# A change to a kernel

A Trainium2 kernel in raw Bass. Each change is traced through the code before it is run; then its result is given, and at the end why.

## The inputs

From the reference program:

~~~python
kernel_name = 'mk_adaln_ffn_d1_seqx_r2_f14d94'
~~~

The reference program's inputs, by name, type and shape:

~~~text
x: float32 [4, 1024, 1024]
fside_BxSxS_0: float32 [4, 1024, 1024]
cond_512: float32 [4, 256]
L0_cond_w: float32 [1024]
L0_cond_u: float32 [1024]
L0_ffn_W1: float32 [4096, 1024]
L0_ffn_W2: float32 [1024, 4096]
~~~

## The kernel

This version passes the check below. Parts that the changes do not touch are left out, as marked.

~~~python
from contextlib import ExitStack
import concourse.bass as bass
from concourse import mybir
P = 128
ALU = mybir.AluOpType
ACT = mybir.ActivationFunctionType
F16 = mybir.dt.float16
F32 = mybir.dt.float32
I8 = mybir.dt.int8
I16 = mybir.dt.int16
I32 = mybir.dt.int32
AX_X = mybir.AxisListType.X
# ... lines 13 to 18 left out
ACT_SCALE = 16.0
# ... lines 20 to 30 left out
def adaln_ffn_kernel(nc, x, fside, cond, w, u, w1, w2, out):
    B, HALVES, CT, _, T = x.shape
    TD = cond.shape[1]
    STEPS = w1.shape[0]
    DT = w2.shape[0]
    FT = w2.shape[2]
    FPS = FT // STEPS
    BLOCKS = B * HALVES
    TILES = BLOCKS * CT
    KH = CT // 2
    H = T // 2
# ... lines 42 to 45 left out
    PROD = 2 * KH * P
    LAST = STEPS - 1
    SPLIT = 4
    KH2 = 2 * SPLIT
    CHAIN = STEPS + 2
    END_CHECKS = DT * (BLOCKS - 2)
    assert DT == STEPS == CT == 8 and HALVES == 2 and FPS == 4 and CHUNK == FT * P
    with ExitStack() as ctx:
        def sb(name, shape, dt):
            return ctx.enter_context(nc.sbuf_tensor(name, shape, dt))
        def sem(name):
            return ctx.enter_context(nc.semaphore(name))
        w1_half = nc.dram_tensor("w1_half", [STEPS, P, CHUNK], F16).ap()
        w2_half = nc.dram_tensor("w2_half", [DT, P, CHUNK], F16).ap()
        w1s = nc.dram_tensor("w1s", [STEPS, P, 7, 2, KH * P], F16).ap()
        w1_full = w1.rearrange("s p j c m -> s p (j c m)")
        w2_full = w2.rearrange("s p f m -> s p (f m)")
# ... lines 63 to 67 left out
        wp_ring = w_ring[:, :, :].rearrange("p s (r f q m) -> p s r f q m", r=2, f=2, q=KH)
# ... lines 69 to 76 left out
        mo_flat = sb("mo", [P, 7 * KH * 2 * H], F16)
        mo = mo_flat[:, :].rearrange("p (o q a t) -> p o q a t", o=7, q=KH, a=2)
# ... lines 79 to 82 left out
        m_st = sb("m_st", [P, 3, 2, T], F32)
        m_quads = m_st[:, :, :, :].rearrange("p s k (h t) -> p s (k h) t", h=2)
        sp5 = sb("sp5", [P, 2, 2 * H], F32)
# ... lines 86 to 98 left out
        RAMP = sb("RAMP", [P, T], F32)
        q16 = sb("q16", [P, 2, FPS, T], I16)
        a32 = sb("a32", [P, FPS, T], F32)
        a_quads = a32[:, :, :].rearrange("p (k h) n -> p k h n", k=2)
        q_quads = q16[:, :, :, :].rearrange("p s (k h) (j t) -> p s k h j t", k=2, j=2)
        tt_flat = sb("tt", [P, 4 * T], F32)
        tt = tt_flat[:, 0:2 * T].rearrange("p (s t) -> p s t", s=4)
        tq = tt_flat[:, :].rearrange("p (o n) -> p o n", o=4)
        chk_full = tt_flat[:, 2 * T:4 * T]
        xy = sb("xy", [P, 4, T], F32)
        x_in, y_out = xy[:, 0:2, :], xy[:, 2:4, :]
        xy_quads = xy[:, :, :].rearrange("p c (i t) -> p c i t", i=2)
        w2_sums = [sp5[:, :, :].bitcast(F16).rearrange("p a n -> p (a n)"),
# ... lines 112 to 119 stand in the diff
        cond_sb = act[:, FT - 4:FT, :, :].bitcast(F32).rearrange("p f a t -> p (f a t)")[:, 0:B * TD].rearrange(
            "p (b t) -> p b t", b=B)
        u_sb = sb("u_sb", [P, CT], F32)
        ogain = sb("ogain", [P, B], F32)
        ogain_neg = sb("ogain_neg", [P, B], F32)
        ogain_gneg = sb("ogain_gneg", [P, B], F32)
        decay = sb("decay", [P, B, CT], F32)
        lndec = sb("lndec", [P, B, CT], F32)
        tail = sb("tail", [P, B, CT], F32)
        bonus = sb("bonus", [P, B, CT], F32)
        setup = m_st[:, 2, 1, :]
        gap = setup[:, 0:B * CT].rearrange("p (b c) -> p b c", b=B)
        e_sb, eu_sb, w_sb = (setup[:, 32 + CT * k:32 + CT * (k + 1)] for k in range(3))
# ... lines 133 to 148 left out
        y_end = [halves[7][:, 0, :], halves[2][:, 1, :]]
# ... lines 150 to 156 left out
        s_w1cast = [sem(f"s_w1cast{k}") for k in range(STEPS)]
        s_w2cast = [sem(f"s_w2cast{k}") for k in range(DT)]
        s_w1copy = [sem(f"s_w1copy{k}") for k in range(STEPS)]
# ... lines 160 to 201 left out
        s_mo = sem("s_mo")
# ... lines 203 to 215 left out
        s_p7 = sem("s_p7")
        s_seed = sem("s_seed")
        s_sp5 = sem("s_sp5")
        s_u4 = sem("s_u4")
        s_c22 = sem("s_c22")
        s_q11 = sem("s_q11")
        s_q12 = sem("s_q12")
        s_q21 = sem("s_q21")
        s_gelu = sem("s_gelu")
        s_ahi = sem("s_ahi")
        s_alo = sem("s_alo")
        s_y = sem("s_y")
        g_y = sem("g_y")
# ... lines 229 to 235 stand in the diff
        s_w2store = [sem(f"s_w2store{k}") for k in range(2)]
        s_gt = sem("s_gt")
        s_ghi = sem("s_ghi")
        s_glo = sem("s_glo")
        s_y11 = sem("s_y11")
        s_y12 = sem("s_y12")
        s_y21 = sem("s_y21")
        s_xcopy = sem("s_xcopy")
        s_acc = [sem(f"s_acc{k}") for k in range(4)]
        s_ev = sem("s_ev")
        s_yend = sem("s_yend")
        s_resend = sem("s_resend")
        s_vote = sem("s_vote")
# ... lines 249 to 254 left out
        def tile_of(g):
            n, t = g // CT, g % CT
            return n % BLOCKS // 2, n % 2 == 0, (t % 2) * KH + t // 2, CT * (n // 2) + t
        def unit(n, s):
            return STEPS * (n - 1) + s
# ... lines 260 to 263 left out
        def emptied(q, c):
# ... lines 265 to 267 left out
            return (s_q11, s_q12, s_q21)[c], STEPS * m + (r if r <= SPLIT else r - 2) + 1
        def lo_half(n, s, h):
            return 2 * s + h if n == 0 else 2 * STEPS + 2 * (STEPS - SPLIT) * (n - 1) + 2 * (s - SPLIT) + h
        def quad_unit(n, s):
            return SPLIT * (n - 1) + s
# ... lines 273 to 276 left out
        def q_at(s, k, h):
            return q_quads[:, s % 2, k, h, :, :] if s < SPLIT else q16[:, s % 2, 2 * k:2 * k + 2, H * h:H * h + H]
# ... lines 279 to 286 left out
        def quad(dram, e, c):
            return dram[4 * e + c // 2:4 * e + 4:2, :, H * (c % 2):H * (c % 2 + 1)].rearrange("i p t -> p i t")
        def event(e, c):
            return ((0, 0), (0, 3), (0, 1), (1, 0), (0, 2), (1, 3), (1, 1), (1, 2)).index((e, c))
        def added(n, i):
            return 4 * (n - 1) + i // 4
        def buffer_free(engine, n, i):
            if added(n, i) > 0:
                engine.wait_ge(s_acc[i % 4], 16 * added(n, i))
            elif i % 4 < 2:
                engine.wait_ge(s_res[i % 4], DT // 2)
            else:
                engine.wait_ge(s_store[i % 4 - 2], 16 * DT // 2)
        def quantised0(s, j):
            if s in (2, 3):
# ... lines 302 to 308 stand in the diff
            return (g // 2) % 3
        def y_half(d, h):
            return (2 * d + h if d > 1 else 2 * h + d) + 1
        def y_all(n, d):
            return y_half(d, 1) if n == 0 else 2 * DT + DT * (n - 1) + d + 1
        def w2_part(d, h):
            return w2_half[d].rearrange("p (h n) -> p h n", h=2)[:, h, :]
        def ring_chunks():
            for s in range(STEPS):
                for h in range(2):
                    g, pair = w1_pair(s, h)
                    yield (w1_half[g].rearrange("p (h n) -> p h n", h=2)[:, pair, :], SLOT, [(s_w1cast[g], 16)],
                           [(s_h0, FPS * s + 2 * h + 2), (s_wsum, 4 * (s + 1))])
# ... lines 322 to 327 left out
            ready = [(s_wstore[k], 16 * STEPS) for k in range(2)] + [(s_w1copy[t], 16 * 3) for t in range(STEPS)]
            ready_y = [(s_w2store[k], 16 * 4) for k in range(2)]
            for n in range(1, BLOCKS):
                flat = [w1s[s].rearrange("p r f q -> p (r f q)") for s in range(STEPS)]
# ... lines 332 to 370 left out
                for s in range(SPLIT + 2, STEPS):
# ... lines 372 to 376 left out
                yield h73(LAST)
                yield w2_part(1, 1), SLOT, [], [(s_y, y_all(n, 1))]
                yield h4(LAST)
# ... lines 380 to 383 left out
        def _(sp):
# ... lines 385 to 389 left out
            def ring_load(times=1):
                for _ in range(times):
                    i = loads[0]
                    if i == len(chunks):
                        return
                    loads[0] = i + 1
                    src, size, ready, _ = chunks[i]
                    for flag_of, count in ready:
                        sp.wait_ge(flag_of, count)
                    if i >= RING:
                        for flag_of, count in chunks[i - RING][3]:
                            sp.wait_ge(flag_of, count)
                    dst = w_ring[:, i % RING, 0:size]
                    if len(src.shape) == 3:
                        dst = dst.rearrange("p (i n) -> p i n", i=2)
                    sp.dma_start(dst, src).then_inc(s_ring[i % RING], 16)
# ... lines 406 to 417 left out
                sp.dma_start(R[:, g % 2, :], x[b, int(late), c]).then_inc(s_r[g % 2], 16)
            def residual(n, d):
                k, uses = d % 2, uses_of(n, d)
                if uses > 0:
                    sp.wait_ge(s_res[k], uses)
                sp.dma_start(x_in[:, k, :], x[n % BLOCKS // 2, 1 - n % 2, d]).then_inc(s_x[k], 16)
            def copy_x(n, i):
                sp.dma_start(out[n // 2, 1 - n % 2, 2 * i:2 * i + 2], x[n // 2, 1 - n % 2, 2 * i:2 * i + 2]).then_inc(s_xcopy, 16)
            def store(n, d):
                k = d % 2
                sp.wait_ge(s_res[k], uses_of(n, d) + 1)
                sp.dma_start(out[n % BLOCKS // 2, 1 - n % 2, d], y_out[:, k, :]).then_inc(s_store[k], 16)
# ... lines 430 to 452 stand in the diff
                    sp.dma_start(w1s[s][:, WP5 + 2 * r:WP5 + 2 * r + 2, :, :],
                                 wsum_out[2 * (s % 2) + r]).then_inc(s_wstore[s % 2], 16)
            def store_w2sums(k):
                for r in range(2):
                    sp.wait_ge(s_w2sum, 4 * k + 2 * r + 2)
                    sp.dma_start(w2s[k // 2][:, 2 * r:2 * r + 2, k % 2, :], w2_sums[r]).then_inc(s_w2store[r], 16)
            load_tile(0)
            load_tile(1)
            for t in range(2, CT):
                if t == 2:
                    for _ in range(2):
                        ring_load()
                if t == 3:
                    for _ in range(2):
                        ring_load()
                if t in (5, 6):
                    ring_load(2)
# ... lines 470 to 472 left out
            def ffn_first():
                g0 = CT
                for s in range(STEPS):
                    ring_load(2)
# ... lines 477 to 483 left out
                ring_load()
                store_w2sums(0)
                ring_load(3)
                for d in range(2, DT):
                    store(0, d - 2)
                    residual(0, d)
                    ring_load()
                    if d in (2, 4, 6):
                        store_w2sums(d // 2)
                    ring_load()
                    if d < 6:
                        load_tile(g0 + 3 + d)
            def ffn_block(n):
                nxt = n + 1 < BLOCKS
                g0, at = CT * (n + 1), DT * (n - 1)
                ring_load()
                if nxt:
                    load_tile(g0 + 1)
                ring_load()
                if n > 1:
                    load_check(at - 1)
                for s in range(1, SPLIT + 1):
                    ring_load(3)
                    if n == 1 and s == 1:
# ... lines 508 to 563 stand in the diff
            ffn_first()
            for n in range(1, BLOCKS):
                ffn_block(n)
            residual_end(BLOCKS - 1, DT - 1)
            store_end(BLOCKS - 1, DT - 1)
            for k in range(2):
                sp.wait_ge(s_store[k], 16 * (DT // 2 + 2 * k))
            for k in range(4):
                sp.wait_ge(s_acc[k], 16 * (added(BLOCKS - 1, 2 * DT) - k // 3))
            def general_block(m):
                n = BLOCKS + m
                for t in range(CT):
# ... lines 576 to 578 left out
                for t in range(STEPS + DT):
# ... lines 580 to 582 left out
                    elif t < STEPS + 2:
                        sp.wait_ge(g_h, FT * m + FPS * (t - 1))
                    else:
                        sp.wait_ge(g_y, DT * m + t - STEPS - 1)
                    src = w1_full[t] if t < STEPS else w2_full[t - STEPS]
                    sp.dma_start(w_gen[:, t % 2, :], src).then_inc(g_w[t % 2], 16)
                    if t >= STEPS + 2:
                        store(n, t - STEPS - 2)
                        residual(n, t - STEPS)
# ... lines 592 to 601 left out
        def _(pool):
            for s in range(STEPS):
                g = (0, 2, 1, 3, 4, 5, 6, 7)[s]
                pool.wait_ge(s_r[s % 2], 16 * (s // 2 + 1))
                pool.dma_start(w1_half[g], w1_full[g]).then_inc(s_w1cast[g], 16)
                if s % 2 == 1:
                    pool.dma_start(w2_half[s // 2], w2_full[s // 2]).then_inc(s_w2cast[s // 2], 16)
            for d in range(DT // 2, DT):
                pool.wait_ge(s_h0, FPS * (d - 1))
                pool.dma_start(w2_half[d], w2_full[d]).then_inc(s_w2cast[d], 16)
            for s in range(STEPS):
# ... lines 613 to 617 left out
            for n in range(1, BLOCKS):
                dram = out[n // 2, 1 - n % 2]
                pool.wait_ge(s_xcopy, 16 * 4 * n)
                for e, c in ((0, 0), (0, 3), (0, 1), (1, 0), (0, 2), (1, 3), (1, 1), (1, 2)):
# ... lines 622 to 626 left out
                    pool.dma_start(quad(dram, e, c), xy_quads[:, k, :, :], accum_op=ALU.add).then_inc(s_acc[k], 16)
                for k in range(4):
                    pool.wait_ge(s_acc[k], 16 * added(n, 8))
                for d in range(DT if n + 1 < BLOCKS else LAST):
                    pool.wait_ge(s_ev, DT * (n - 1) + d + 1)
                    pool.dma_start(dram[d], xy[:, d % 4, :], accum_op=ALU.add).then_inc(s_acc[d % 4], 16)
            for d in range(DT):
                pool.wait_ge(s_w2cast[d], 16)
            for s in range(STEPS):
                pool.wait_ge(s_w1copy[s], 16 * 3)
            for k in range(4):
                pool.wait_ge(s_acc[k], 16 * (added(BLOCKS - 1, 2 * DT) - k // 3))
        @block.tensor
        def _(pe):
# ... lines 641 to 646 left out
            def first_hidden():
# ... lines 648 to 655 left out
                for t in range(KH):
                    pe.wait_ge(s_mix, t + 1)
                    for s in range(2):
                        for j in range(FPS):
                            mm = tile_product(s, j, t, t == 0, t == KH - 1)
                            if t == KH - 1:
# ... lines 662 to 672 left out
                for s in range(2):
                    for j in range(FPS):
                        pe.wait_ge(s_reseed, FPS * s + j + 1)
                        for t in range(KH, CT - 2):
# ... lines 677 to 701 left out
            def product(dst, k, r, op, fresh, need=None):
                for f in range(2):
                    for q in range(KH):
                        if need is not None and f == 0:
                            pe.wait_ge(s_mo, need(q))
                        for p in range(2):
                            mm = pe.matmul(dst[:, f, :], wp_ring[:, k, r, f, q, :], mo[:, op, q, p, :],
                                           start=(fresh and f == 0 and q == 0 and p == 0),
                                           stop=(q == KH - 1 and p == 1), skip_group_check=True)
                return mm
            def bank_free(n, s, q):
                if q < 2:
                    pe.wait_ge(*quantised0(LAST, FPS - 1))
# ... lines 715 to 722 left out
            def products_15(n, s):
                q = hid(n, s)
                at, ready = 4 * (q % 2), 3 * KH * (n - 1)
# ... lines 726 to 755 left out
            def y_product(n, e, dst, k, op, fresh, units, stored):
                for i in range(2):
                    for s in units:
                        if e == 0 and i == 0:
                            pe.wait_ge(s_glo, 4 * quad_unit(n, s) + stored)
# ... lines 761 to 810 left out
            def output0(d, h):
                k, y = loaded(), d % 4
                if h == 0:
                    if d < 4:
                        pe.wait_ge(*quantised0(LAST - 1, FPS - 1))
                    else:
                        pe.wait_ge(s_res[d % 2], d // 2 - 1)
                for f in range(FT // 2):
                    s, j = (f % KH2 // 2, 2 * (f // KH2) + f % 2) if h == 0 else (SPLIT + f // FPS, f % FPS)
                    if d == 0 and f % 2 == 0:
                        pe.wait_ge(s_alo, lo_half(0, s, j // 2) + 1)
# ... lines 822 to 825 left out
            def output(n, d, k, units):
                if units[0] == SPLIT:
                    pe.wait_ge(*((emptied(hid(n, LAST - 1 + d // 4), (0, 2, None, 1)[d % 4])) if d % 4 != 2 else
                                 (s_sp5, hid(n, LAST - 1 + d // 4) + 1)))
                for s in units:
                    for j in range(FPS):
                        if d == 0 and j % 2 == 0:
                            pe.wait_ge(s_alo, lo_half(n, s, j // 2) + 1)
                        for p in range(2):
                            mm = pe.matmul(bank[d][:, :], w2_ring[:, k, FPS * (s - SPLIT) + j, :],
                                           act[:, act_at(n, s) + j, p, :],
                                           start=(s == SPLIT and j == 0 and p == 0),
                                           stop=(s == LAST and j == FPS - 1 and p == 1))
                if units[-1] == LAST:
                    mm.then_inc(s_y, 1)
            def output_end(n, d):
                k = loaded()
                pe.wait_ge(*emptied(hid(n, LAST), 1))
                pe.wait_ge(s_ev, DT * (n - 1) + 3)
                for c in range(2):
                    for s in range(SPLIT, STEPS):
                        for j in range(FPS):
                            for p in range(2):
                                mm = pe.matmul(y_end[c], w2_ring[:, k, FPS * (s - SPLIT) + j, :],
                                               act[:, act_at(n, s) + j, p, c * H:(c + 1) * H],
                                               start=(s == SPLIT and j == 0 and p == 0),
                                               stop=(s == LAST and j == FPS - 1 and p == 1))
                    mm.then_inc(s_yend if c == 0 else s_y, 1)
            first_hidden()
            for s in range(4, STEPS):
# ... lines 856 to 861 left out
            for n in range(1, BLOCKS):
# ... lines 863 to 882 left out
                for s in range(SPLIT + 2, STEPS):
# ... lines 884 to 889 left out
                products_73(n, LAST)
                held.append(loaded())
                output(n, 1, held[1], (4, 5))
                product_4(n, LAST)
# ... lines 894 to 898 left out
                for d in range(4, DT if n + 1 < BLOCKS else LAST):
                    output(n, d, loaded(), (4, 5, 6, 7))
            output_end(BLOCKS - 1, LAST)
            pe.wait_ge(s_vote, 13)
            pe.matmul(f_ps[0:1, 0:1], verdict[:, 0:1], ones, start=True, stop=True).then_inc(s_votes, 1)
            def general_block(m):
                n = BLOCKS + m
                pe.wait_ge(s_out, CT * (n + 1))
                for s in range(STEPS):
# ... lines 908 to 917 left out
                for d in range(DT):
                    pe.wait_ge(g_w[d % 2], 16 * (DT * m + STEPS // 2 + d // 2 + 1))
# ... lines 920 to 934 left out
        def _(act_e):
# ... lines 936 to 990 left out
            def mix_hi(g):
                act_e.wait_ge(s_out, g + 1)
                sc.activation(mix0[:, tile_of(g)[2], 0, :], m_st[:, m_slot(g), g % 2, :], ACT.Copy).then_inc(s_mixhi, 1)
            def operands_hi(n, q):
                g, at = CT * n + 2 * q, KH * (n - 1) + q
                slot = m_slot(g)
                act_e.wait_ge(s_out, g + 2)
                if n == 1:
                    act_e.wait_ge(s_h0, FT)
                    for k in range(2):
                        act_e.wait_ge(s_wstore[k], 16 * STEPS)
# ... lines 1002 to 1036 left out
            def quantise11(n, s):
# ... lines 1038 to 1042 left out
                if s == 1:
                    act_e.wait_ge(s_chk, DT * (n - 1))
                if s == SPLIT + 1 and n + 1 < BLOCKS:
                    act_e.wait_ge(s_chk, DT * (n - 1) + 2)
# ... lines 1047 to 1057 left out
            def gelu(n, s, h):
# ... lines 1059 to 1061 left out
                elif h == 0:
# ... lines 1063 to 1067 left out
                m, r = (n, s - 1) if s > 0 else (n - 1, LAST)
                if m > 0 and r < SPLIT:
                    act_e.wait_ge(s_glo, 4 * quad_unit(m, r) + 1 + h)
                elif m >= 0:
                    act_e.wait_ge(s_alo, lo_half(m, r, h) + 1)
                src = q23 if n == 0 and s in (2, 3) else q16
                sc.activation(a32[:, 2 * h:2 * h + 2, :], src[:, s % 2, 2 * h:2 * h + 2, :], ACT.Gelu_apprx_tanh,
                              scale=QSTEP).then_inc(s_gelu, 1)
            def act_hi(n, s, h):
                f = act_at(n, s) + 2 * h
                act_e.wait_ge(s_gelu, half_of(n, s, h) + 1)
                if n > 0 and s == SPLIT:
                    act_e.wait_ge(s_y, y_all(n - 1, LAST))
                if n > 0 and s > SPLIT:
                    act_e.wait_ge(s_p4, part_y(n, 1) + 1)
                sc.activation(act[:, f:f + 2, 0, :], a32[:, 2 * h:2 * h + 2, :], ACT.Copy,
                              scale=ACT_SCALE).then_inc(s_ahi, 1)
            def quads_hi_11(n, s):
                act_e.wait_ge(s_gelu, half_of(n, s, 0) + 1)
                act_e.wait_ge(s_y, y_all(n - 1, LAST))
# ... lines 1088 to 1092 left out
            def quads_hi_t(n, s):
                for r in range(2):
                    act_e.wait_ge(s_gt, 3 * quad_unit(n, s) + 1 + 2 * r)
                    sc.activation(ao_two(s, T1 + 2 * r, 0),
                                  tq[:, 2 * r:2 * r + 2, :].rearrange("p o (j t) -> p (o j) t", j=2), ACT.Copy, scale=QUAD_SCALE).then_inc(s_ghi, 1)
            def y_quad(n, e, c):
                i, q = event(e, c), part_y(n, e)
                act_e.wait_ge((s_p2, s_p3, s_p4)[c], q + 1)
                buffer_free(act_e, n, i)
                sc.activation(xy_quads[:, i % 4, :, :], halves[4 * (q % 2) + (0, 3, 1)[c]], ACT.Copy,
                              scale=1.0 / QUAD_SCALE).then_inc((s_y11, s_y12, s_y21)[c], 1)
            def output_out(n, *tiles):
                for d in tiles:
                    act_e.wait_ge(s_y, y_all(n, d))
                    buffer_free(act_e, n, DT + d)
# ... lines 1108 to 1119 stand in the diff
                if t + 1 < CT:
                    exps(t + 1, t)
                else:
                    for b in range(2 * FPS):
                        spill23_of(b)
                        reseed01(b)
                if t > 0:
                    mix_hi(t - 1)
                reciprocal(t, s_gate, t + 1)
                if t + 1 < CT:
                    gate_exp(t + 1)
                if t == KH:
                    for b in range(2 * FPS):
# ... lines 1133 to 1135 left out
            def hidden_block0(g0):
# ... lines 1137 to 1143 left out
                for s in range(4, STEPS):
# ... lines 1145 to 1159 left out
            def chained_block(n, nxt, g0, at):
                seed(hid(n, 0))
                spill_p5(hid(n, 0))
                if n > 1:
                    check_i8(at - 2)
                quantise11(n, 0)
                seed(hid(n, 1))
                spill_p5(hid(n, 1))
                if n > 1:
                    check_i8(at - 1)
                quantise12(n, 0)
                if nxt:
                    tile_group(g0 + 1)
                gelu(n, 0, 0)
                quantise11(n, 1)
                quads_hi_11(n, 0)
                for s in range(2, SPLIT + 1):
                    quantise21(n, s - 2)
                    gelu(n, s - 2, 1)
                    seed(hid(n, s))
                    quads_hi_2(n, s - 2)
                    spill_p5(hid(n, s))
                    quads_hi_t(n, s - 2)
                    quantise12(n, s - 1)
                    gelu(n, s - 1, 0)
# ... lines 1185 to 1191 stand in the diff
                quads_hi_t(n, SPLIT - 1)
                seed(part_y(n, 0))
                quantise12(n, SPLIT)
                gelu(n, SPLIT, 0)
                act_hi(n, SPLIT, 0)
                spill_p5(part_y(n, 0))
                if nxt:
                    tile_group_between(g0 + 2)
                quantise21(n, SPLIT)
                gelu(n, SPLIT, 1)
# ... lines 1202 to 1221 stand in the diff
                seed(hid(n, SPLIT + 2))
                spill_p5(hid(n, SPLIT + 2))
# ... lines 1224 to 1230 stand in the diff
                act_hi(n, SPLIT + 1, 0)
                quantise21(n, SPLIT + 1)
                gelu(n, SPLIT + 1, 1)
                seed(hid(n, LAST))
# ... lines 1235 to 1241 stand in the diff
                act_hi(n, SPLIT + 2, 0)
                quantise21(n, SPLIT + 2)
                gelu(n, SPLIT + 2, 1)
                act_hi(n, SPLIT + 2, 1)
# ... lines 1246 to 1252 stand in the diff
                quantise21(n, LAST)
                gelu(n, LAST, 1)
# ... lines 1255 to 1278 stand in the diff
                    output_out(n, 5)
                    if n + 2 < BLOCKS:
                        tile_group(g0 + CT)
                    operands_hi(n + 1, 3)
# ... lines 1283 to 1290 stand in the diff
            tile_group(CT + 4)
            operands_hi(1, 1)
            tile_group(CT + 5)
            tile_group(CT + 6)
            operands_hi(1, 2)
            tile_group(CT + 7)
            reciprocal(CT + 7, s_gate, CT + 8)
            operands_hi(1, 3)
            tile_group(2 * CT)
            for n in range(1, BLOCKS):
                chained_block(n, n + 1 < BLOCKS, CT * (n + 1), DT * (n - 1))
            def general_exps(g):
                b, late, c, pg = tile_of(g)
# ... lines 1304 to 1311 left out
            def general_block(m):
# ... lines 1313 to 1320 left out
                for s in range(STEPS):
# ... lines 1322 to 1337 left out
        def _(dve):
# ... lines 1339 to 1422 left out
            def mixed_out(g):
                scaled_out(g, ogain_neg, m_st[:, m_slot(g), g % 2, :])
# ... lines 1425 to 1483 left out
            def divide(g):
                newton(g, 0)
                newton(g, 1)
                mixed_out(g)
            def mix_lo(g):
                c = tile_of(g)[2]
                dve.wait_ge(s_mixhi, g + 1)
                v.tensor_tensor(mix0[:, c, 1, :], m_st[:, m_slot(g), g % 2, :], mix0[:, c, 0, :],
                                ALU.subtract).then_inc(s_mix, 1)
            def operand_sums(n, q):
                g, at = CT * n + 2 * q, KH * (n - 1) + q
                quad = m_quads[:, m_slot(g), :, :]
                dve.wait_ge(s_out, g + 2)
                if at > 0:
                    dve.wait_ge(s_mo, 3 * at)
                if n > 1 and q == 0:
                    dve.wait_ge(s_glo, 4 * quad_unit(n - 1, SPLIT))
# ... lines 1501 to 1505 left out
            def operands_lo(n, q):
                at = KH * (n - 1) + q
                quad = m_quads[:, m_slot(CT * n + 2 * q), :, :]
                dve.wait_ge(s_mohi, 3 * at + 1)
                v.tensor_tensor(mo[:, B11, q, 1, :], quad[:, 0, :], mo[:, B11, q, 0, :], ALU.subtract).then_inc(s_mo, 1)
                dve.wait_ge(s_mohi, 3 * at + 2)
                v.tensor_tensor(mo[:, B21:B22 + 1, q, 1, :], quad[:, 2:4, :], mo[:, B21:B22 + 1, q, 0, :],
                                ALU.subtract).then_inc(s_mo, 1)
                dve.wait_ge(s_mohi, 3 * at + 3)
                v.tensor_tensor(mo[:, T1:T4 + 1, q, 1, :], tt, mo[:, T1:T4 + 1, q, 0, :],
                                ALU.subtract).then_inc(s_mo, 1)
# ... lines 1517 to 1529 left out
            def weight_sums2(k):
# ... lines 1531 to 1534 left out
                if k == 0:
                    dve.wait_ge(s_wstore[1], 16 * STEPS)
                    dve.wait_ge(s_gelu, half_of(0, LAST - 1, 1) + 1)
# ... lines 1538 to 1556 left out
            def quantise22(n, s):
# ... lines 1558 to 1562 left out
                if s == 1:
                    dve.wait_ge(s_chk, DT * (n - 1))
# ... lines 1565 to 1584 left out
            def act_lo(n, s, h):
                i, f = lo_half(n, s, h), act_at(n, s) + 2 * h
                dve.wait_ge(s_ahi, i + 1)
                v.scalar_tensor_tensor(out=act[:, f:f + 2, 1, :], in0=a32[:, 2 * h:2 * h + 2, :], scalar=ACT_SCALE,
                                       in1=act[:, f:f + 2, 0, :], op0=ALU.mult, op1=ALU.subtract).then_inc(s_alo, 1)
            def quad_sums(n, s):
                k = quad_unit(n, s)
                dve.wait_ge(s_gelu, half_of(n, s, 1) + 1)
                if k > 0:
                    dve.wait_ge(s_glo, 4 * k)
                if s == 0:
                    dve.wait_ge(s_mo, 3 * KH * n)
                    dve.wait_ge(s_chk, DT * (n - 1))
# ... lines 1598 to 1602 left out
            def quads_lo_11(n, s):
                dve.wait_ge(s_ghi, 4 * quad_unit(n, s) + 1)
                v.scalar_tensor_tensor(out=ao[:, s, B11, :, 1, :], in0=a_quads[:, 0, 0, :].rearrange("p (j t) -> p j t", j=2), scalar=QUAD_SCALE,
                                       in1=ao[:, s, B11, :, 0, :], op0=ALU.mult, op1=ALU.subtract).then_inc(s_glo, 1)
            def quads_lo_2(n, s):
                dve.wait_ge(s_ghi, 4 * quad_unit(n, s) + 2)
                v.scalar_tensor_tensor(out=ao_two(s, B21, 1), in0=a_quads[:, 1, :, :].rearrange("p h (j t) -> p (h j) t", j=2),
                                       scalar=QUAD_SCALE, in1=ao_two(s, B21, 0), op0=ALU.mult, op1=ALU.subtract).then_inc(s_glo, 1)
            def quads_lo_t(n, s, r):
                k = quad_unit(n, s)
                dve.wait_ge(s_ghi, 4 * k + 3 + r)
                dve.wait_ge(s_gt, 3 * k + 1 + 2 * r)
                v.scalar_tensor_tensor(out=ao_two(s, T1 + 2 * r, 1),
                                       in0=tq[:, 2 * r:2 * r + 2, :].rearrange("p o (j t) -> p (o j) t", j=2),
                                       scalar=QUAD_SCALE, in1=ao_two(s, T1 + 2 * r, 0),
                                       op0=ALU.mult, op1=ALU.subtract).then_inc(s_glo, 1)
            def result(n, d, ps, s_done, count, scale):
                k, uses = d % 2, uses_of(n, d)
                dve.wait_ge(s_done, count)
                dve.wait_ge(s_x[k], 16 * (uses + 1))
                if uses > 0:
                    dve.wait_ge(s_store[k], 16 * (uses + (k if n >= BLOCKS else 0)))
                v.scalar_tensor_tensor(out=y_out[:, k, :], in0=ps[:, :], scalar=scale, in1=x_in[:, k, :],
                                       op0=ALU.mult, op1=ALU.add).then_inc(s_res[k], 1)
            def result_end(n, d):
# ... lines 1628 to 1637 stand in the diff
            def check(at):
                full, small = check_buffers(at)
                dve.wait_ge(s_chki8, at + 1)
                v.scalar_tensor_tensor(out=full, in0=small, scalar=1.0 / W_SCALE, in1=full,
                                       op0=ALU.mult, op1=ALU.not_equal, accum_out=bad[:, at:at + 1]).then_inc(s_chk, 1)
            factors()
            for t in range(CT):
                for p in range(4):
                    if t == 0 and p == 1:
                        series()
                    part(p, t)
                    if p == 3 and t > 0:
                        mix_lo(t - 1)
            divide(CT - 1)
# ... lines 1652 to 1691 left out
            def convert(n, q):
                operand_sums(n, q)
                operands_lo(n, q)
            def output_block0(g0):
                weight_sums2(0)
                convert(1, 0)
# ... lines 1698 to 1707 left out
                convert(1, 1)
# ... lines 1709 to 1720 left out
                convert(1, 2)
# ... lines 1722 to 1728 left out
                divide(g0 + 7)
                convert(1, 3)
# ... lines 1731 to 1733 left out
            def chained_block(n, nxt, g0, at):
# ... lines 1735 to 1739 left out
                if n > 1:
                    check(at - 2)
                mix(0, 1, 2)
                quantise22(n, 0)
                if n > 1:
                    check(at - 1)
                mix(0, 3)
                seed_u4(hid(n, 1))
                for s in range(2, SPLIT + 1):
                    quad_sums(n, s - 2)
                    quads_lo_11(n, s - 2)
                    quads_lo_2(n, s - 2)
                    quantise22(n, s - 1)
                    quads_lo_t(n, s - 2, 0)
# ... lines 1754 to 1760 stand in the diff
                quads_lo_2(n, SPLIT - 1)
                quads_lo_t(n, SPLIT - 1, 0)
                quads_lo_t(n, SPLIT - 1, 1)
                quantise22(n, SPLIT)
                mix(1, 3)
                act_lo(n, SPLIT, 0)
                seed_u4(part_y(n, 0))
# ... lines 1768 to 1778 stand in the diff
                y22(n, 1)
                mix(4, 0)
                mix(4, 1)
# ... lines 1782 to 1788 stand in the diff
                seed_u4(hid(n, SPLIT + 2))
# ... lines 1790 to 1838 stand in the diff
            output_block0(CT)
            for n in range(1, BLOCKS):
                chained_block(n, n + 1 < BLOCKS, CT * (n + 1), DT * (n - 1))
            dve.wait_ge(s_vsq, TILES)
            dve.wait_ge(s_ekx, TILES)
            dve.wait_ge(s_sig, TILES)
            v.reduce_max(verdict[:, 1:2], vsum[:, :], AX_X).then_inc(s_vote, 1)
            v.reduce_max(verdict[:, 2:3], ksum[:, :], AX_X).then_inc(s_vote, 1)
            v.reduce_max(verdict[:, 3:4], u_sb[:, :], AX_X).then_inc(s_vote, 1)
            v.reduce_max(verdict[:, 4:5], decay[:, :, :].rearrange("p b c -> p (b c)"), AX_X).then_inc(s_vote, 1)
            v.reduce_max(verdict[:, 5:6], rsum[:, :], AX_X).then_inc(s_vote, 1)
            dve.wait_ge(s_vote, 5)
# ... lines 1851 to 1855 left out
            dve.wait_ge(s_chk, BLOCKS * DT)
# ... lines 1857 to 1861 left out
            result_end(BLOCKS - 1, LAST)
# ... lines 1863 to 1936 left out
def kernel(**inputs):
# ... lines 1938 to 1945 left out
    CT, FT, T = C // 128, F // 128, S // 2
# ... lines 1947 to 1967 left out
~~~

## The check

Each version is built for the chip and then run in the instruction-level simulator with its race detector on. The run must end, and the outputs must be finite and agree with the reference within bounds. A version can fail by a data race, a semaphore race, a deadlock, NaN or inf, wrong values, a read of memory that it has not written, or a refusal by the build. The simulator fills memory that was never written with NaN and refuses most reads of bytes that still belong to an earlier tile. The race detector takes semaphore waits and drains, with what follows from them, as order. Queue order serves between TensorE's matmuls and transposes, except in the row-tile case below; on another engine it does not order a compute instruction's write after an earlier compute instruction's read, whatever the distance. It also counts as data races, when nothing orders them, two engines on one PSUM bank and 32-partition quadrant, reads included; two matmuls from different row tiles of one tiling mode into one bank and quadrant; and two Pool instructions in which different Q7 cores both read or both write the same 16 partitions, the cores being counted from each operand's start partition. A wait on an engine's compute instruction covers its earlier compute instructions. Most reads of SBUF or PSUM bytes last written under another tensor's name are refused, padding included.

## Change 1, to the kernel above

~~~diff
--- before.py
+++ after.py
@@ -112,8 +112,8 @@
                    q16[:, 0, :, :].bitcast(F16).rearrange("p a n -> p (a n)")]
         w2_sums = [buf.rearrange("p (r n) -> p r n", r=2) for buf in w2_sums]
         chk_i8 = q16[:, 1, 0, :].bitcast(I8)
-        end_full = m_st[:, 0, :, :].rearrange("p k t -> p (k t)")
-        end_i8 = m_st[:, 2, 0, 0:T // 2].bitcast(I8)
+        end_full = [m_st[:, k, :, :].rearrange("p k t -> p (k t)") for k in range(2)]
+        end_i8 = [m_st[:, 2, 0, k * T // 2:(k + 1) * T // 2].bitcast(I8) for k in range(2)]
         spill01 = act[:, 2 * KH2:3 * KH2, :, :].bitcast(F32).rearrange("p f a t -> p f (a t)")
         spill23 = act[:, 3 * KH2:4 * KH2, :, :].bitcast(F32).rearrange("p f a t -> p f (a t)")
         q23 = act[:, 2 * KH2:2 * KH2 + FPS, :, :].bitcast(I16).rearrange("p (s h) a t -> p s (h a) t", s=2)
@@ -229,7 +229,7 @@
         s_x = [sem(f"s_x{k}") for k in range(2)]
         s_res = [sem(f"s_res{k}") for k in range(2)]
         s_store = [sem(f"s_store{k}") for k in range(2)]
-        s_chkload = sem("s_chkload")
+        s_chkload = [sem(f"s_chkload{k}") for k in range(2)]
         s_chki8 = sem("s_chki8")
         s_chk = sem("s_chk")
         s_w2sum = sem("s_w2sum")
@@ -302,7 +302,10 @@
                 return s_q23, FPS * (s - 2) + j + 1
             return s_q0, FPS * (s if s < 2 else s - 2) + j + 1
         def check_buffers(at):
-            return (chk_full, chk_i8) if at < END_CHECKS else (end_full, end_i8)
+            return (chk_full, chk_i8) if at < END_CHECKS else (end_full[at % 2], end_i8[at % 2])
+        def check_rows(at):
+            full = w1_full if at < 4 * STEPS else w2_full
+            return full[at // 4 % STEPS].rearrange("p (i m) -> i p m", i=4)[at % 4]
         def half_of(n, s, h):
             return 2 * (STEPS * n + s) + h
         def m_slot(g):
@@ -430,23 +433,22 @@
             def residual_end(n, d):
                 for k in range(4):
                     sp.wait_ge(s_acc[k], 16 * added(n, 8))
-                sp.wait_ge(s_acc[1], 16 * (added(n, 2 * DT - 3) + 1))
-                sp.dma_start(x_in[:, 1, :], out[n // 2, 1 - n % 2, d]).then_inc(s_x[1], 16)
+                sp.wait_ge(s_alo, lo_half(n, LAST, 1) + 1)
+                sp.dma_start(a32[:, 0, :], out[n // 2, 1 - n % 2, d]).then_inc(s_x[1], 16)
             def store_end(n, d):
                 sp.wait_ge(s_resend, 1)
                 sp.dma_start(out[n // 2, 1 - n % 2, d][:, 0:H], y_out[:, 1, 0:H]).then_inc(s_store[1], 16)
                 sp.wait_ge(s_res[1], uses_of(n, d) + 1)
                 sp.dma_start(out[n // 2, 1 - n % 2, d][:, H:T], y_out[:, 1, H:T]).then_inc(s_store[1], 16)
             def load_check(at):
-                full = w1_full if at < 4 * STEPS else w2_full
-                if at > 0:
-                    sp.wait_ge(s_chk, at)
                 if at == END_CHECKS:
                     sp.wait_ge(s_mo, 3 * KH * (BLOCKS - 1))
-                elif at % DT == 0 and at < END_CHECKS:
-                    sp.wait_ge(s_glo, 4 * quad_unit(at // DT + 1, SPLIT))
-                sp.dma_start(check_buffers(at)[0], full[at // 4 % STEPS].rearrange("p (i m) -> i p m", i=4)[at % 4]).then_inc(
-                    s_chkload, 16)
+                elif at < END_CHECKS:
+                    if at > 0:
+                        sp.wait_ge(s_chk, at)
+                    if at % DT == 0:
+                        sp.wait_ge(s_glo, 4 * quad_unit(at // DT + 1, SPLIT))
+                sp.dma_start(check_buffers(at)[0], check_rows(at)).then_inc(s_chkload[at % 2], 16)
             def store_sums(s):
                 for r in range(2):
                     sp.wait_ge(s_wsum, 4 * s + 2 * r + 2)
@@ -508,56 +510,42 @@
                         store(0, DT - 2)
                         store(0, DT - 1)
                     copy_x(n, s - 1)
-                    if not nxt:
-                        load_check(at + s - 1)
+                    if not nxt and s == 1:
+                        load_check(at)
+                        load_check(at + 1)
                     if nxt and s == 2:
                         load_tile(g0 + 2)
                     ring_load()
                 ring_load(5)
-                load_check(at if nxt else at + 4)
                 if nxt:
+                    load_check(at)
                     load_tile(g0 + 3)
-                ring_load()
-                ring_load(3)
-                load_check(at + 1 if nxt else at + 5)
+                ring_load(4)
                 if nxt:
+                    load_check(at + 1)
                     load_tile(g0 + 4)
-                ring_load(2)
-                ring_load(2)
-                ring_load(2)
+                ring_load(6)
                 if nxt:
                     load_tile(g0 + 5)
-                else:
-                    load_check(at + 6)
                 ring_load(3)
-                load_check(at + 2 if nxt else at + 7)
+                if nxt:
+                    load_check(at + 2)
                 ring_load(2)
                 if nxt:
                     load_tile(g0 + 6)
-                else:
-                    load_check(at + 8)
-                ring_load(2)
-                if not nxt:
-                    load_check(at + 9)
-                ring_load(4)
-                if not nxt:
-                    load_check(at + 10)
+                ring_load(6)
                 if nxt:
                     load_tile(g0 + 7)
-                load_check(at + 3 if nxt else at + 11)
-                ring_load(2)
-                ring_load(2)
-                load_check(at + 4 if nxt else at + 12)
-                if not nxt:
-                    load_check(at + 13)
+                    load_check(at + 3)
+                ring_load(4)
+                if nxt:
+                    load_check(at + 4)
                 ring_load(2)
                 if n + 2 < BLOCKS:
                     load_tile(g0 + CT)
-                if not nxt:
-                    load_check(at + 14)
-                load_check(at + 5 if nxt else at + 15)
-                ring_load()
-                ring_load()
+                if nxt:
+                    load_check(at + 5)
+                ring_load(2)
                 if nxt:
                     load_check(at + 6)
                 ring_load(2)
@@ -1108,12 +1096,20 @@
                     sc.activation(xy[:, d % 4, :], bank[d][:, :], ACT.Copy, scale=1.0 / ACT_SCALE).then_inc(s_ev, 1)
             def check_i8(at):
                 full, small = check_buffers(at)
-                act_e.wait_ge(s_chkload, 16 * (at + 1))
+                act_e.wait_ge(s_chkload[at % 2], 16 * (at // 2 + 1))
                 if at < END_CHECKS:
                     act_e.wait_ge(s_gelu, half_of(at // DT + 1, SPLIT - 1 if at % DT < 2 else LAST, 1) + 1)
-                if at > 0:
-                    act_e.wait_ge(s_chk, at)
+                    if at > 0:
+                        act_e.wait_ge(s_chk, at)
+                elif at >= END_CHECKS + 2:
+                    act_e.wait_ge(s_chk, at - 1)
                 sc.activation(small, full, ACT.Copy, scale=W_SCALE).then_inc(s_chki8, 1)
+            def end_check_i8(*ats):
+                for at in ats:
+                    if END_CHECKS < at < 2 * STEPS * FPS - 1:
+                        act_e.wait_ge(s_chk, at)
+                        act_e.dma_start(check_buffers(at + 1)[0], check_rows(at + 1)).then_inc(s_chkload[(at + 1) % 2], 16)
+                    check_i8(at)
             exps(0, 0)
             gate_exp(0)
             for t in range(CT):
@@ -1185,7 +1181,7 @@
                     quantise11(n, s)
                     quads_hi_11(n, s - 1)
                     if not nxt:
-                        check_i8(at + s - 2)
+                        end_check_i8(at + 2 * s - 4, at + 2 * s - 3)
                 quantise21(n, SPLIT - 1)
                 gelu(n, SPLIT - 1, 1)
                 quads_hi_2(n, SPLIT - 1)
@@ -1202,20 +1198,26 @@
                 act_hi(n, SPLIT, 1)
                 y_quad(n, 0, 0)
                 seed(part_y(n, 1))
-                check_i8(at if nxt else at + 3)
+                if nxt:
+                    check_i8(at)
+                else:
+                    end_check_i8(at + 6)
                 spill_p5(part_y(n, 1))
                 y_quad(n, 0, 1)
                 if nxt:
                     tile_group_between(g0 + 3)
                 y_quad(n, 1, 0)
                 y_quad(n, 0, 2)
-                check_i8(at + 1 if nxt else at + 4)
+                if nxt:
+                    check_i8(at + 1)
+                else:
+                    end_check_i8(at + 7)
                 seed(hid(n, SPLIT + 1))
                 spill_p5(hid(n, SPLIT + 1))
                 if nxt:
                     tile_group(g0 + 4)
                 else:
-                    check_i8(at + 5)
+                    end_check_i8(at + 8)
                 y_quad(n, 1, 1)
                 quantise11(n, SPLIT + 1)
                 y_quad(n, 1, 2)
@@ -1224,7 +1226,7 @@
                 if nxt:
                     tile_group(g0 + 5)
                 else:
-                    check_i8(at + 6)
+                    end_check_i8(at + 9)
                 quantise12(n, SPLIT + 1)
                 gelu(n, SPLIT + 1, 0)
                 quantise11(n, SPLIT + 2)
@@ -1235,7 +1237,7 @@
                 act_hi(n, SPLIT + 1, 1)
                 spill_p5(hid(n, LAST))
                 if not nxt:
-                    check_i8(at + 7)
+                    end_check_i8(at + 10)
                 quantise12(n, SPLIT + 2)
                 gelu(n, SPLIT + 2, 0)
                 quantise11(n, LAST)
@@ -1246,7 +1248,7 @@
                 if nxt:
                     tile_group_between(g0 + 6)
                 else:
-                    check_i8(at + 8)
+                    end_check_i8(at + 11)
                 quantise12(n, LAST)
                 gelu(n, LAST, 0)
                 act_hi(n, LAST, 0)
@@ -1255,24 +1257,15 @@
                 act_hi(n, LAST, 1)
                 if nxt:
                     operands_hi(n + 1, 0)
-                else:
-                    check_i8(at + 9)
-                check_i8(at + 2 if nxt else at + 10)
-                output_out(n, 0)
-                if nxt:
+                    check_i8(at + 2)
+                    output_out(n, 0)
                     tile_group_between(g0 + 7)
-                else:
-                    check_i8(at + 11)
-                output_out(n, 1)
-                if nxt:
+                    output_out(n, 1)
                     operands_hi(n + 1, 1)
-                else:
-                    check_i8(at + 12)
-                output_out(n, 2)
-                check_i8(at + 3 if nxt else at + 13)
-                output_out(n, 3)
-                check_i8(at + 4 if nxt else at + 14)
-                if nxt:
+                    output_out(n, 2)
+                    check_i8(at + 3)
+                    output_out(n, 3)
+                    check_i8(at + 4)
                     output_out(n, 4)
                     reciprocal(g0 + 7, s_gate, g0 + 8)
                     operands_hi(n + 1, 2)
@@ -1283,8 +1276,12 @@
                     check_i8(at + 5)
                     output_out(n, 6, 7)
                 else:
-                    check_i8(at + 15)
-                    output_out(n, 4, 5, 6)
+                    end_check_i8(at + 12, at + 13)
+                    output_out(n, 0)
+                    end_check_i8(at + 14)
+                    output_out(n, 1)
+                    end_check_i8(at + 15)
+                    output_out(n, 2, 3, 4, 5, 6)
             hidden_block0(CT)
             tile_group_between(CT + 3)
             operands_hi(1, 0)
@@ -1628,10 +1625,10 @@
                 dve.wait_ge(s_x[1], 16 * (uses_of(n, d) + 1))
                 dve.wait_ge(s_acc[3], 16 * (added(n, DT + 3) + 1))
                 dve.wait_ge(s_yend, 1)
-                v.scalar_tensor_tensor(out=y_out[:, 1, 0:H], in0=y_end[0], scalar=1.0 / ACT_SCALE, in1=x_in[:, 1, 0:H],
+                v.scalar_tensor_tensor(out=y_out[:, 1, 0:H], in0=y_end[0], scalar=1.0 / ACT_SCALE, in1=a32[:, 0, 0:H],
                                        op0=ALU.mult, op1=ALU.add).then_inc(s_resend, 1)
                 dve.wait_ge(s_y, y_all(n, d))
-                v.scalar_tensor_tensor(out=y_out[:, 1, H:T], in0=y_end[1], scalar=1.0 / ACT_SCALE, in1=x_in[:, 1, H:T],
+                v.scalar_tensor_tensor(out=y_out[:, 1, H:T], in0=y_end[1], scalar=1.0 / ACT_SCALE, in1=a32[:, 0, H:T],
                                        op0=ALU.mult, op1=ALU.add).then_inc(s_res[1], 1)
             def residual_sum(d):
                 result(0, d, y_ps[d % 4], s_y, y_all(0, d), 1.0 / ACT_SCALE)
@@ -1754,7 +1751,8 @@
                     quads_lo_t(n, s - 2, 1)
                     mix(1, s - 2)
                     if not nxt:
-                        check(at + s - 2)
+                        check(at + 2 * s - 4)
+                        check(at + 2 * s - 3)
                     seed_u4(hid(n, s))
                 quad_sums(n, SPLIT - 1)
                 quads_lo_11(n, SPLIT - 1)
@@ -1768,11 +1766,11 @@
                 mix(2, 0, 1)
                 act_lo(n, SPLIT, 1)
                 mix(2, 2)
-                check(at if nxt else at + 3)
+                check(at if nxt else at + 6)
                 mix(2, 3)
                 y22(n, 0)
                 mix(3, 0, 1)
-                check(at + 1 if nxt else at + 4)
+                check(at + 1 if nxt else at + 7)
                 seed_u4(part_y(n, 1))
                 mix(3, 2)
                 mix(3, 3)
@@ -1782,7 +1780,7 @@
                 seed_u4(hid(n, SPLIT + 1))
                 mix(4, 2)
                 if not nxt:
-                    check(at + 5)
+                    check(at + 8)
                 mix(4, 3)
                 quantise22(n, SPLIT + 1)
                 mix(5, 0)
@@ -1790,49 +1788,41 @@
                 act_lo(n, SPLIT + 1, 0)
                 mix(5, 1)
                 if not nxt:
-                    check(at + 6)
+                    check(at + 9)
                 quantise22(n, SPLIT + 2)
                 act_lo(n, SPLIT + 1, 1)
                 mix(5, 2)
                 if not nxt:
-                    check(at + 7)
+                    check(at + 10)
                 seed_u4(hid(n, LAST))
                 act_lo(n, SPLIT + 2, 0)
                 mix(5, 3)
                 if not nxt:
-                    check(at + 8)
+                    check(at + 11)
                 act_lo(n, SPLIT + 2, 1)
                 quantise22(n, LAST)
                 act_lo(n, LAST, 0)
                 mix(6, 0)
                 act_lo(n, LAST, 1)
-                if nxt:
-                    convert(n + 1, 0)
-                else:
-                    check(at + 9)
+                if not nxt:
+                    for k in range(12, 16):
+                        check(at + k)
+                    return
+                convert(n + 1, 0)
                 mix(6, 1)
-                check(at + 2 if nxt else at + 10)
+                check(at + 2)
                 mix(6, 2)
-                if not nxt:
-                    check(at + 11)
                 mix(6, 3)
                 mix(7, 0)
-                if nxt:
-                    convert(n + 1, 1)
-                else:
-                    check(at + 12)
+                convert(n + 1, 1)
                 mix(7, 1)
-                check(at + 3 if nxt else at + 13)
+                check(at + 3)
                 mix(7, 2, 3)
-                check(at + 4 if nxt else at + 14)
-                if nxt:
-                    divide(g0 + 7)
-                    convert(n + 1, 2)
-                else:
-                    check(at + 15)
-                if nxt:
-                    convert(n + 1, 3)
-                    check(at + 5)
+                check(at + 4)
+                divide(g0 + 7)
+                convert(n + 1, 2)
+                convert(n + 1, 3)
+                check(at + 5)
                 if n + 2 < BLOCKS:
                     part(0, g0 + CT)
             hidden_block0(CT)
~~~

### Trace

1. Diff, in order.
- `end_full` and `end_i8` become two buffers each: m_st slots 0 and 1, and the two halves of `m_st[:, 2, 0, :]`.
- `s_chkload` becomes two semaphores, chosen by `at % 2`.
- `check_buffers` picks by parity; `check_rows` names the DRAM source.
- `residual_end` loads into `a32[:, 0, :]` behind s_alo instead of `x_in[:, 1, :]` behind s_acc[1].
- `load_check` loses its s_chk wait for `at >= END_CHECKS`.
- SP `ffn_block`: the last block loads only `at` and `at + 1`, both at s == 1.
- ACT: `check_i8` gets parity counts; `end_check_i8` issues the other end loads from the ACT queue; the calls move.
- DVE: `result_end` reads a32; the checks move; the last block returns early.

2. Sizes. The unrolling of 64 checks (`2 * STEPS * FPS`) against `BLOCKS * DT` gives BLOCKS = 8 and END_CHECKS = 48. A check row is 4096/4 = 1024 fp32 elements, and `end_full[k]` has 2T, so T = 512. `end_i8[k]` is T/2 = 256 words = 1024 bytes, at words 0..255 and 256..511 of `m_st[:, 2, 0]`. `setup` is `m_st[:, 2, 1]`, so there is no overlap. ACT may issue a plain fp32 to fp32 DMA (HWDGE, no cast).

3. Are the m_st bytes free at loads 48 and 49? Load 48 waits `s_mo >= 3 * KH * 7 = 84`, all the increments of `operands_lo` for blocks 1..7. Those wait on s_mohi, so the ACT reads are covered too. Load 49 follows on SP, after that wait. `check_i8(48)` and `check_i8(49)` write end_i8 after these loads. Order is present for the buffers.

4. Coverage of loads. SP: 0..47 in blocks 1..7, then 48 and 49. ACT: `END_CHECKS < at < 63`, so at = 49 loads 50, at = 50 loads 51, and at = 62 loads 63. Each is loaded once. DVE runs 48,49 / 50,51 / 52,53, then 54, 55, 56, 57, 58, 59, then 60..63. ACT has the same list.

5. Reuse of buffers on the ACT loads. Before load 50, ACT waits `s_chk >= 49`, so check(48), the last user of end_full[0], is done. Before load 63 it waits `s_chk >= 62`, so check(61) is done. `check_i8(50)` overwrites end_i8[0] after `s_chk >= 49`, which again is check(48). For 63 the wait is 62. These close.

6. Does ACT waiting on the same step's DVE check make a cycle? At s = 2, `end_check_i8(49)` waits for check(48). On DVE that check stands behind `quantise22(n, 1)`, `quads_lo_t` and `mix`. Their ACT inputs (`gelu`, `quads_hi_t`) precede it on the ACT queue. check(49) needs `s_chki8 >= 50`, which ACT gives next. At s = 3, at = 51 waits for check(50), likewise. `seed_u4(hid(n, s))` stands behind the checks, but the ACT `quantise11(n, s)`, which stands before them, does not need it. At the end, 61 waits for check(60), behind `act_lo(n, LAST, 1)`, which needs the earlier `act_hi(n, LAST, 1)`. No cycle on the printed lines.

7. Parity semaphores in the ordinary range. Load `at` waits `s_chk >= at`, so check(at-1) is done, hence check(at-2) and its load on the same semaphore. `check_i8(at)` waits `16 * (at // 2 + 1)`: at = 0 gives 16, at = 1 gives 16, at = 46 gives 384, at = 47 gives 384. Sound up to 47.

8. The crossing to the end range. Block 7 on SP: `ring_load()`, `ring_load()`, `load_check(47)`, then at s = 1 `ring_load(3)`, `copy_x(7, 0)`, `load_check(48)`, `load_check(49)`. Load 47 waits `s_chk >= 47`, so load 46 has been consumed; load 48 on s_chkload[0] is safe. Load 49 increments s_chkload[1], the semaphore of load 47. Does anything hold load 49 until load 47 has landed? The old wait `sp.wait_ge(s_chk, at)` would have. It is now under `elif at < END_CHECKS`, and 49 takes neither branch. Load 48 waits only for s_mo = 84, reached by convert(7, 3) in block 6, before check(45). `copy_x` has no wait.

9. Do the three ring loads supply the order? Eight loads are printed before `ffn_first`, before any ring release, so RING is at least 8. `ffn_first` has 16 + 1 + 3 + 12 = 32 more on printed lines, against 16 w1 and 16 w2 half chunks, so SP enters block 1 about eight chunks ahead. A step takes four chunks (`ring_load(3)` and `ring_load()`). The fifth load of the block then waits for about chunk 4 of that block, products of unit 1, given RING = 8. The matching ACT lines are `seed(hid(n, 1))` and `spill_p5(hid(n, 1))`, both before `check_i8(at - 1)`. So such a release does not imply that `check_i8(47)` has met its wait. A release of a product that needs `seed_u4(hid(n, 1))`, behind check(47) on DVE, would imply it. RING and most release lists are left out, so this remains open; the count points against it.

10. Consequence. ACT waits `s_chkload[1] >= 384` for load 47. Starting at 368, load 49's increments may supply some or all of the 16 while load 47 is in flight. The Trainium skill on DMA says that two DMAs in flight on one semaphore can meet a wait before the first has landed, and that completion is not FIFO per issuing engine. Issue order on SP gives nothing. That is a wait which different increments can meet.

11. Remaining semaphore hand-over: load 50 from ACT follows `s_chk >= 49`, so load 48 is complete; load 51 follows `check_i8(49)` on ACT and `s_chk >= 50`. Clean.

12. `residual_end`: `s_alo >= lo_half(7, 7, 1) + 1 = 72` is the last act_lo, which itself waits for s_ahi. Both engines are finished with a32. The DRAM row d = 7 has its quad accumulations covered by `added(n, 8)` on all four s_acc, and the pool's last loop stops before d = 7. `result_end` waits on s_x[1] before reading a32. Closed.

13. DVE early return: the dropped `mix(6, 1)` to `mix(7, 3)` in the last block concern next-block tiles; the body of `mix` is left out. Tiles end at 64, so nothing is needed there.

14. Weighing. Buffers, counts and the a32 move hold. The fault met first is the shared s_chkload[1] between loads 47 and 49 after the removed s_chk wait, unless an unprinted ring release orders them. The forecast is a semaphore race at `check_i8(47)`.

Verdict before the run: it fails with a semaphore race (chance of passing: 34 in 100).

### Result

The version failed with a semaphore race.

~~~text
SemaphoreRace: SP (I-1311) increments semaphore 218:s_chkload1 from 384 to 400 and is not ordered after Activation (I-24212)'s wait for it >= 384, which can be met by SP (I-1301) (incremented it to 384) and also by this update: on hardware the wait may pass after either.
~~~

## Trying a fix

Steps 8 to 10 found it: Activation's wait >= 384 is check_i8(47)'s, SP I-1301 is load 47 (384), and SP I-1311 is load 49 (400). Load 49 needs `s_chk >= 48`, completion of check(47), the wait removed from it.

~~~diff
--- before.py
+++ after.py
@@ -442,5 +442,7 @@
                 sp.dma_start(out[n // 2, 1 - n % 2, d][:, H:T], y_out[:, 1, H:T]).then_inc(s_store[1], 16)
             def load_check(at):
-                if at == END_CHECKS:
+                if at > END_CHECKS:
+                    sp.wait_ge(s_chk, at - 1)
+                elif at == END_CHECKS:
                     sp.wait_ge(s_mo, 3 * KH * (BLOCKS - 1))
                 elif at < END_CHECKS:
~~~

Load 49 now follows check(47), hence check_i8(47) and its counted wait. The kernel before the change held load 48 at this place behind the same count, so check(47) should be reachable without that load. Loads 50 to 63 already sit behind the matching checks. What remains is a second fault hidden by the first: a cycle through the moved checks and left-out lines, or bytes of the two end buffers. Chance of passing: 79 in 100.

The patched version passed the check.

The run confirms that load 49 may wait for `s_chk >= 48` without a deadlock, and that no second fault shows; it was not run on a chip. The patch cures the fault. It holds load 49, and what stands behind it on SP, until check(47) is done; `s_chki8 >= 48` would order enough. The cause's "the wait removed from it" is inexact: the removed wait gave load 49 `s_chk >= 49`.

## Why change 1 failed

An increment that a wait did not count is safe when it is ordered after that wait or after the increments that it counted. The message applies that rule, and the Trainium skill on DMA agrees: two DMAs in flight on one semaphore can meet a wait early. Before the change, `sp.wait_ge(s_chk, at)` stood before every load but the first. On a chip ACT could convert `chk_full` before load 47 has fully landed; not run.

The trace in hindsight. The forecast was right, and by the real cause. Steps 8 and 10 decided it, and their values recount correctly.

Step 1's "the last block loads only `at` and `at + 1`" does not hold for SP: with at = 48, `load_check(at - 1)` also loads 47 there, as step 8 says.

Step 9 rests on left-out lines (RING, most release lists), and its "RING is at least 8" is an inference from the loads that are printed. The result settles its doubt: no ring release orders load 49. Step 13 rests on the unseen body of `mix`. The patched version keeps the early return and the a32 move of step 12.

To carry over. When a DMA load loses its wait because its buffer is new, check whether it still shares a semaphore with an earlier load. If the consumer's wait for that earlier load does not count its increment, something must order its increment after that wait, or after the increments which that wait counted.
